# A change to a kernel

A Trainium2 kernel in Tile. Each change is traced through the code before it is run; then its result is given, and at the end why.

## The inputs

The reference program's inputs, by name, type and shape:

~~~text
x: float32 [32, 128, 512]
cond_1024: float32 [32, 512]
L0_cond_ln_g: float32 [512]
L0_cond_ln_b: float32 [512]
L0_cond_Wg: float32 [512, 512]
L0_cond_bg: float32 [512]
L0_cond_Wb: float32 [512, 512]
L0_cond_bb: float32 [512]
L0_cond_Wqkv: float32 [1536, 512]
L0_cond_bqkv: float32 [1536]
L0_cond_Wp: float32 [512, 512]
L0_cond_bp: float32 [512]
L0_cond_W1: float32 [2048, 512]
L0_cond_b1: float32 [2048]
L0_cond_W2: float32 [512, 2048]
L0_cond_b2: float32 [512]
L1_cond_norm1_w: float32 [512]
L1_cond_film1_w: float32 [512, 1024]
L1_cond_film1_b: float32 [1024]
L1_cond_q_w: float32 [512, 512]
L1_cond_q_b: float32 [512]
L1_cond_k_w: float32 [512, 512]
L1_cond_k_b: float32 [512]
L1_cond_v_w: float32 [512, 512]
L1_cond_v_b: float32 [512]
L1_cond_proj_w: float32 [512, 512]
L1_cond_proj_b: float32 [512]
L1_cond_norm2_w: float32 [512]
L1_cond_film2_w: float32 [512, 1024]
L1_cond_film2_b: float32 [1024]
L1_cond_mlp_w1: float32 [512, 2048]
L1_cond_mlp_b1: float32 [2048]
L1_cond_mlp_w2: float32 [2048, 512]
L1_cond_mlp_b2: float32 [512]
~~~

## The kernel

This version passes the check below.

~~~python
from contextlib import ExitStack
import concourse.bass as bass
import concourse.tile as tile
from concourse import mybir
from concourse.bass import ts
from concourse.masks import make_identity
from concourse._compat import with_exitstack
FP = mybir.dt.float32
FR = mybir.dt.float32r
HP = mybir.dt.float16
BF = mybir.dt.bfloat16
AF = mybir.ActivationFunctionType
ALU = mybir.AluOpType
AX = mybir.AxisListType
B, N, D = 32, 128, 512
P = 128
KC = D // P
HEADS, HD = 16, 32
F = 4 * D
FC = F // P
G = 4
NG = B // G
EPS_LN = 1e-5
EPS_RMS = 1e-6
ISD = float(D) ** -0.5
C_BQ0, C_BK0, C_BV0, C_BQ1, C_BK1, C_BV1, C_B1 = range(0, 28, 4)
NCOLS = C_B1 + FC
(R_BG, R_LNG, R_LNB, R_BB, R_SC1, R_SH1, R_N1, R_SC2, R_SH2, R_N2,
 R_BP0, R_BP1, R_B2) = range(13)
PARTS = ((0, 0), (0, 1), (1, 0))
@with_exitstack
def cond_seq_kernel(ctx: ExitStack, tc, x, condT, wcond, w0, w1, wm1, wm2, cols, rows, out):
    nc = tc.nc
    ctx.enter_context(nc.allow_non_contiguous_dma(reason="broadcast rows"))
    const = ctx.enter_context(tc.tile_pool(name="const", bufs=1))
    big = ctx.enter_context(tc.tile_pool(name="big", bufs=18))
    vp = ctx.enter_context(tc.tile_pool(name="vp", bufs=5))
    dp = ctx.enter_context(tc.tile_pool(name="dp", bufs=5))
    pp = ctx.enter_context(tc.tile_pool(name="pp", bufs=8))
    lp = ctx.enter_context(tc.tile_pool(name="lp", bufs=7))
    sm = ctx.enter_context(tc.tile_pool(name="sm", bufs=4))
    dram = ctx.enter_context(tc.tile_pool(name="dram", bufs=1, space=bass.MemoryType.DRAM))
    ps_mm = ctx.enter_context(tc.tile_pool(name="ps_mm", bufs=2, space=bass.MemoryType.PSUM))
    ps_s = ctx.enter_context(tc.tile_pool(name="ps_s", bufs=2, space=bass.MemoryType.PSUM))
    ps_e = ctx.enter_context(tc.tile_pool(name="ps_e", bufs=4, space=bass.MemoryType.PSUM))
    def mm_tile(name):
        return ps_mm.tile([P, D], FP, tag="mm", name=name)
    def s_tile(name):
        return ps_s.tile([P, D], FP, tag="s", name=name)
    def e_bank(name):
        return ps_e.tile([P, D], FP, tag="e", name=name)
    def w_tile(name, dt=FR, shape=(P, KC, D)):
        return big.tile(list(shape), dt, tag="w", name=name)
    def d_tile(name, dt=FR, shape=(P, 2, D)):
        return dp.tile(list(shape), dt, tag="d", name=name)
    def p_tile(name, dt=FP, shape=(P, D)):
        return pp.tile(list(shape), dt, tag="p", name=name)
    def l_tile(name):
        return lp.tile([P, D], FP, tag="l", name=name)
    def r_tile(name):
        return const.tile([P, D], FP, tag="row", bufs=3, name=name)
    def chunks(t, n=KC):
        return t.rearrange("p (c f) -> p c f", c=n)
    def load(t, src):
        nc.sync.dma_start(out=t, in_=src)
        return t
    def row_of(r, n=P, make=p_tile):
        t = make(f"row{r}")
        load(t[:n], rows[r].partition_broadcast(n))
        return t
    ident = const.tile([P, P], FP, name="ident")
    make_identity(nc, ident)
    neghalf = const.tile([P, 1], FP, name="neghalf")
    nc.gpsimd.memset(neghalf, -0.5)
    col = load(const.tile([P, NCOLS], FP, name="col"), cols)
    cT = load(const.tile([P, KC, B], FP, name="cT"), condT)
    def colb(name, o):
        t = p_tile(name, shape=(P, KC, P))
        nc.vector.tensor_copy(t, col[:, o : o + KC, None].to_broadcast([P, KC, P]))
        return t
    def split_sb(pair, sl, src):
        hi, lo = (t[sl] for t in pair)
        nc.vector.tensor_copy(hi, src)
        nc.gpsimd.tensor_tensor(lo, src, hi.bitcast(FP), ALU.subtract)
    def split_ps(pair, sl, ps):
        hi, lo = (t[sl] for t in pair)
        nc.scalar.copy(hi, ps)
        nc.vector.tensor_tensor(lo, ps, hi.bitcast(FP), ALU.subtract)
    def w_pair(name):
        return w_tile(f"{name}h"), w_tile(f"{name}l")
    def d_pair(name):
        t = d_tile(name)
        return t[:, 0], t[:, 1]
    def load_split(name, src):
        pair = w_pair(name)
        for k in range(KC):
            st = load(p_tile(f"{name}s{k}"), src[:, k])
            split_sb(pair, (slice(None), k), st)
        return pair
    def sub(pair, *sl):
        return tuple(t[(slice(None), *sl)] for t in pair)
    def mm3(make, terms, done=None):
        calls = [(a[pa], b[pb]) for a, b in terms for pa, pb in PARTS]
        n = len(calls)
        st = {}
        def call(j):
            if j == 0:
                st["ps"] = make()
            nc.tensor.matmul(st["ps"], *calls[j], start=(j == 0), stop=(j == n - 1))
            if j == n - 1 and done:
                done(st["ps"])
        return [lambda j=j: call(j) for j in range(n)]
    def run(*streams):
        order = sorted(
            ((j + 0.5) / len(s), i, j) for i, s in enumerate(streams) for j in range(len(s))
        )
        for _, i, j in order:
            streams[i][j]()
    mod = [dram.tile([B, D], FP, name=f"mod{j}") for j in range(6)]
    def cond_product(j):
        wc = load(w_tile(f"wc{j}", FP), wcond[:, j])
        ps = mm_tile(f"psc{j}")
        for k in range(KC):
            nc.tensor.matmul(ps[:B], cT[:, k, :], wc[:, k, :], start=(k == 0), stop=(k == KC - 1))
        return ps[:B]
    def cond_l0():
        g = p_tile("cg")[:B]
        a = p_tile("ca")[:B]
        b = p_tile("cb")[:B]
        ps = cond_product(0)
        nc.vector.tensor_tensor(g, ps, row_of(R_BG, B)[:B], ALU.add)
        nc.vector.tensor_tensor(a, g, row_of(R_LNG, B)[:B], ALU.mult)
        nc.sync.dma_start(out=mod[0], in_=a)
        nc.vector.tensor_tensor(g, g, row_of(R_LNB, B)[:B], ALU.mult)
        nc.vector.tensor_tensor(g, g, row_of(R_BB, B)[:B], ALU.add)
        ps = cond_product(1)
        nc.vector.tensor_tensor(b, ps, g, ALU.add)
        nc.sync.dma_start(out=mod[1], in_=b)
    def cond_scale(i, r_sc, r_n):
        a = p_tile(f"ca{i}")[:B]
        ps = cond_product(2 + 2 * i)
        nc.vector.scalar_tensor_tensor(a, ps, 1.0, row_of(r_sc, B)[:B], ALU.add, ALU.add)
        nc.vector.tensor_tensor(a, a, row_of(r_n, B)[:B], ALU.mult)
        nc.sync.dma_start(out=mod[2 + 2 * i], in_=a)
    def cond_shift(i, r_sh):
        b = p_tile(f"cb{i}")[:B]
        ps = cond_product(3 + 2 * i)
        nc.vector.tensor_tensor(b, ps, row_of(r_sh, B)[:B], ALU.add)
        nc.sync.dma_start(out=mod[3 + 2 * i], in_=b)
    def mod_tile(j, b):
        return load(l_tile(f"mod{j}_{b}"), mod[j][b].partition_broadcast(P))
    xs = [[x[ts(b, P), :] for b in range(B)]]
    for n in range(2):
        xs.append([dram.tile([P, D], FP, name=f"xs{n}_{b}") for b in range(B)])
    def load_x(layer, b, tag="x"):
        return load(l_tile(f"{tag}{layer}_{b}"), xs[layer][b])
    def stats_of(name, t, kind):
        st = sm.tile([P, 6], FP, tag="st", name=f"st{name}")
        nc.vector.bn_stats(st, t)
        mv = sm.tile([P, 2], FP, tag="mv", name=f"mv{name}")
        nc.vector.bn_aggr(mv, st)
        v = sm.tile([P, 1], FP, tag="v", name=f"v{name}")
        if kind == "ln":
            nc.vector.tensor_scalar(v, mv[:, 1:2], EPS_LN, None, ALU.add)
        else:
            nc.vector.scalar_tensor_tensor(
                v, mv[:, 0:1], mv[:, 0:1], mv[:, 1:2], ALU.mult, ALU.add
            )
            nc.vector.tensor_scalar(v, v, EPS_RMS, None, ALU.add)
        r = sm.tile([P, 1], FP, tag="r", name=f"r{name}")
        nc.gpsimd.tensor_tensor(r, v, neghalf, ALU.pow)
        return mv[:, 0:1], r
    hs = {}
    def prep(layer, b):
        g, i = divmod(b, G)
        name = f"n{layer}_{b}"
        if i == 0:
            hs[layer, g] = (
                w_pair(name),
                w_tile(f"{name}f", FP) if layer == 1 else None,
                sm.tile([P, G], FP, tag="us", name=f"us{name}") if layer == 1 else None,
            )
        pair, full, us = hs[layer, g]
        X = load_x(layer, b)
        m, r = stats_of(name, X, "rms" if layer else "ln")
        sc, sh = mod_tile(2 * layer, b), mod_tile(2 * layer + 1, b)
        h = p_tile(f"h{name}")
        if layer == 0:
            nc.vector.scalar_tensor_tensor(h, X, m, sc, ALU.subtract, ALU.mult)
            nc.vector.scalar_tensor_tensor(h, h, r, sh, ALU.mult, ALU.add)
        else:
            nc.vector.scalar_tensor_tensor(h, X, r, sc, ALU.mult, ALU.mult)
            nc.vector.tensor_tensor(h, h, sh, ALU.add)
        if layer == 1:
            nc.vector.scalar_tensor_tensor(
                X, h, 1.0, wu, ALU.mult, ALU.mult, accum_out=us[:, i : i + 1]
            )
        def rest():
            ps = s_tile(f"pst{name}")
            for c in range(KC):
                nc.tensor.transpose(ps[:, ts(c, P)], h[:, ts(c, P)], ident)
            split_ps(pair, (slice(None), slice(None), ts(i, P)), chunks(ps))
            if layer == 1:
                nc.scalar.copy(full[:, :, ts(i, P)], chunks(ps))
        return rest
    row0 = r_tile("row0")
    wu = r_tile("wu")
    W0 = {}
    qk, vs, es, os_ = {}, {}, {}, {}
    def l0_row():
        bvb = colb("bvb0", C_BV0)
        pair = d_pair("bvb0s")
        split_sb(pair, (slice(None),), bvb.rearrange("p c f -> p (c f)"))
        bp = row_of(R_BP0)
        def done(ps):
            nc.vector.scalar_tensor_tensor(row0, ps, ISD, bp, ALU.mult, ALU.add)
        run(mm3(
            lambda: mm_tile("psrow0"),
            [(sub(pair, ts(k, P)), sub(W0["p"], k)) for k in range(KC)],
            done,
        ))
    def values0(b):
        g, i = divmod(b, G)
        hT = hs[0, g][0]
        def done(ps):
            v = vp.tile([P, HEADS, 3, HD], BF, tag="v", name=f"v{b}")
            psv = ps.rearrange("p (h d) -> p h d", h=HEADS)
            nc.scalar.copy(v[:, :, 0], psv)
            r = p_tile(f"vr{b}")
            rv = r.rearrange("p (h d) -> p h d", h=HEADS)
            nc.vector.tensor_tensor(rv, psv, v[:, :, 0], ALU.subtract)
            nc.scalar.copy(v[:, :, 1], rv)
            nc.gpsimd.tensor_tensor(v[:, :, 2], rv, v[:, :, 1], ALU.subtract)
            vs[b] = v
        return mm3(
            lambda: mm_tile(f"psv{b}"),
            [(sub(hT, k, ts(i, P)), sub(W0["v"], k)) for k in range(KC)],
            done,
        )
    def qk0(s):
        g, c = divmod(s, KC)
        hT = hs[0, g][0]
        qk[s] = d_tile(f"qk{s}", FP)
        calls = []
        for a, (nm, bias) in enumerate((("q", C_BQ0), ("k", C_BK0))):
            def done(ps, a=a, bias=bias):
                nc.scalar.activation(
                    qk[s][:, a], ps, AF.Identity, bias=col[:, bias + c : bias + c + 1], scale=1.0
                )
            calls += mm3(
                lambda nm=nm: mm_tile(f"ps{nm}{s}"),
                [(sub(W0[nm], k, ts(c, P)), sub(hT, k)) for k in range(KC)],
                done,
            )
        return calls
    def energies(s):
        banks = [e_bank(f"pse{s}_{r}") for r in range(4)]
        es[s] = banks
        q, k = qk[s][:, 0], qk[s][:, 1]
        def call(i, r):
            nc.tensor.matmul(
                banks[r][:, ts(i, P)],
                q[32 * r : 32 * r + 32, ts(i, P)],
                k[32 * r : 32 * r + 32, ts(i, P)],
                start=True, stop=True,
            )
        return [lambda i=i, r=r: call(i, r) for i in range(G) for r in range(4)]
    def softmax0(s):
        banks = es[s]
        total = sm.tile([P, 4, G], FP, tag="total", name=f"total{s}")
        eT = w_tile(f"eT{s}", HP, (P, 4, 2 * G, P))
        for r in range(4):
            nm = sm.tile([P, G], FP, tag="nm", name=f"nm{s}_{r}", bufs=8)
            nc.vector.tensor_reduce(nm, chunks(banks[r]), AX.X, ALU.max, negate=True)
            e = p_tile(f"e{s}_{r}")
            for i in range(G):
                nc.scalar.activation(
                    e[:, ts(i, P)], banks[r][:, ts(i, P)], AF.Exp,
                    bias=nm[:, i : i + 1], scale=1.0, accum_out=total[:, r, i : i + 1],
                )
            e2 = p_tile(f"e2{s}_{r}", HP, (P, 2, D))
            nc.vector.tensor_copy(e2[:, 0], e)
            nc.gpsimd.tensor_tensor(e2[:, 1], e, e2[:, 0], ALU.subtract)
            nc.sync.dma_start_transpose(out=eT[:, r], in_=e2.rearrange("p a f -> p (a f)"))
        inv = sm.tile([P, 4, G], FP, tag="inv", name=f"inv{s}")
        nc.vector.reciprocal(inv, total)
        nc.vector.tensor_scalar(inv, inv, ISD, None, ALU.mult)
        es[s] = eT, inv
    def heads_out(s):
        g, c = divmod(s, KC)
        eT, inv = es.pop(s)
        if c == 0:
            os_[g] = w_tile(f"o{g}", FP)
        o = os_[g]
        for i in range(G):
            name = f"{s}_{i}"
            ps = s_tile(f"pso{name}")
            for r in range(4):
                v = vs[g * G + i][:, 4 * c + r].rearrange("p a d -> p (a d)")
                for a in range(2):
                    nc.tensor.matmul(
                        ps[:, ts(r, 3 * HD)], eT[:, r, a * G + i], v,
                        start=(a == 0), stop=(a == 1),
                    )
            t = sm.tile([P, 4, HD], FP, tag="ot", name=f"ot{name}", bufs=2)
            nc.vector.tensor_reduce(
                t, ps[:, : 4 * 3 * HD].rearrange("p (r a d) -> p r d a", r=4, a=3), AX.X, ALU.add
            )
            nc.gpsimd.tensor_tensor(
                o[:, i, ts(c, P)].rearrange("p (r d) -> p r d", r=4), t,
                inv[:, :, i : i + 1].to_broadcast([P, 4, HD]), ALU.mult,
            )
    def l0_turn(b):
        g, i = divmod(b, G)
        o = os_[g]
        ps = s_tile(f"psot{b}")
        for c in range(KC):
            nc.tensor.transpose(ps[:, ts(c, P)], o[:, i, ts(c, P)], ident)
        oT = d_pair(f"oT{b}")
        split_ps(oT, (slice(None),), ps)
        return oT
    def l0_end(b, oT):
        X = load_x(0, b, "xe")
        sc, sh = mod_tile(0, b), mod_tile(1, b)
        nc.gpsimd.tensor_tensor(X, X, row0, ALU.add)
        def done(ps):
            nc.vector.tensor_tensor(X, ps, X, ALU.add)
            m, r = stats_of(f"e{b}", X, "ln")
            t = p_tile(f"te{b}")
            nc.vector.scalar_tensor_tensor(t, X, m, sc, ALU.subtract, ALU.mult)
            nc.gpsimd.tensor_tensor(X, X, sh, ALU.add)
            nc.vector.scalar_tensor_tensor(X, t, r, X, ALU.mult, ALU.add)
            nc.sync.dma_start(out=xs[1][b], in_=X)
        return mm3(
            lambda: mm_tile(f"psp{b}"),
            [(sub(oT, ts(k, P)), sub(W0["p"], k)) for k in range(KC)],
            done,
        )
    cq = const.tile([P, KC], FP, name="cq")
    W1 = {}
    def l1_wu():
        wqT = load(w_tile("wu_w", FP), w1[:, 0])
        bb = colb("bwu", C_BK1)
        ps = mm_tile("pswu")
        for k in range(KC):
            nc.tensor.matmul(ps, bb[:, k], wqT[:, k], start=(k == 0), stop=(k == KC - 1))
        nc.vector.tensor_copy(wu, ps)
    def l1_product(nm, ja, jb, extra):
        a = load(w_tile(f"w1r{ja}", FP), w1[:, ja])
        bb = load(w_tile(f"w1r{jb}", FP), w1[:, jb])
        pair = w_pair(f"w1{nm}")
        for c in range(KC):
            ps = mm_tile(f"ps{nm}{c}")
            for k in range(KC):
                nc.tensor.matmul(
                    ps, a[:, k, ts(c, P)], bb[:, k], start=(k == 0), stop=(k == KC - 1)
                )
            split_ps(pair, (slice(None), c), ps)
        W1[nm] = pair
        extra(bb)
    def l1_cq(wkT):
        ps = mm_tile("pscq")
        for c in range(KC):
            for k in range(KC):
                nc.tensor.matmul(
                    ps[:, c : c + 1], wkT[:, k, ts(c, P)], col[:, C_BQ1 + k : C_BQ1 + k + 1],
                    start=(k == 0), stop=(k == KC - 1),
                )
        nc.vector.tensor_copy(cq, ps[:, :KC])
    def l1_row(wp):
        bb = colb("brow1", C_BV1)
        ps = mm_tile("psrow1")
        for k in range(KC):
            nc.tensor.matmul(ps, bb[:, k], wp[:, k], start=(k == 0), stop=(k == KC - 1))
        W1["row"] = r_tile("row1")
        nc.vector.tensor_tensor(W1["row"], ps, row_of(R_BP1), ALU.add)
    Ts, V1, S1 = {}, {}, {}
    def keys1(g):
        hT = hs[1, g][0]
        Ts[g] = w_tile(f"T{g}", FP)
        calls = []
        for c in range(KC):
            def done(ps, c=c):
                nc.scalar.activation(
                    Ts[g][:, c], ps, AF.Identity, bias=cq[:, c : c + 1], scale=1.0
                )
            calls += mm3(
                lambda c=c: mm_tile(f"psT{g}_{c}"),
                [(sub(W1["m"], k, ts(c, P)), sub(hT, k)) for k in range(KC)],
                done,
            )
        return calls
    def values1(g):
        hT = hs[1, g][0]
        V1[g] = w_pair(f"V{g}")
        calls = []
        for i in range(G):
            calls += mm3(
                lambda i=i: mm_tile(f"psV{g}_{i}"),
                [(sub(hT, k, ts(i, P)), sub(W1["vp"], k)) for k in range(KC)],
                lambda ps, i=i: split_ps(V1[g], (slice(None), i), ps),
            )
        return calls
    def scores1(g):
        full = hs[1, g][1]
        ps = e_bank(f"pss{g}")
        S1[g] = ps
        def call(i, c):
            nc.tensor.matmul(
                ps[:, ts(i, P)], Ts[g][:, c, ts(i, P)], full[:, c, ts(i, P)],
                start=(c == 0), stop=(c == KC - 1),
            )
        return [lambda i=i, c=c: call(i, c) for i in range(G) for c in range(KC)]
    def softmax1(g):
        ps, us = S1[g], hs[1, g][2]
        nm = sm.tile([P, G], FP, tag="nm", name=f"nm1_{g}", bufs=8)
        nc.vector.tensor_reduce(nm, chunks(ps), AX.X, ALU.max)
        nc.vector.tensor_tensor(nm, nm, us, ALU.add)
        nc.vector.tensor_tensor(nm, us, nm, ALU.subtract)
        nc.vector.tensor_scalar(nm, nm, ISD, None, ALU.mult)
        total = sm.tile([P, G], FP, tag="total", name=f"total1_{g}")
        e = p_tile(f"e1_{g}")
        for i in range(G):
            nc.scalar.activation(
                e[:, ts(i, P)], ps[:, ts(i, P)], AF.Exp,
                bias=nm[:, i : i + 1], scale=ISD, accum_out=total[:, i : i + 1],
            )
        inv = sm.tile([P, G], FP, tag="inv", name=f"inv1_{g}")
        nc.vector.reciprocal(inv, total)
        nc.vector.tensor_tensor(
            chunks(e), chunks(e), inv[:, :, None].to_broadcast([P, G, P]), ALU.mult
        )
        S1[g] = e
    def turn1(g):
        e = S1[g]
        pst = s_tile(f"psaT{g}")
        for i in range(G):
            nc.tensor.transpose(pst[:, ts(i, P)], e[:, ts(i, P)], ident)
        aT = d_pair(f"aT{g}")
        split_ps(aT, (slice(None),), pst)
        S1[g] = aT
    def out1(g, i):
        b = g * G + i
        X = load_x(1, b, "xe")
        nc.gpsimd.tensor_tensor(X, X, W1["row"], ALU.add)
        def done(ps):
            nc.vector.tensor_tensor(X, ps, X, ALU.add)
            nc.sync.dma_start(out=xs[2][b], in_=X)
        run(mm3(
            lambda: e_bank(f"pso1_{b}"),
            [(sub(S1[g], ts(i, P)), sub(V1[g], i))],
            done,
        ))
    def layer2(g, wa, wb, row2, between):
        hT = hs[2, g][0]
        def hidden(f):
            ps = mm_tile(f"psh{g}_{f}")
            run(mm3(
                lambda: ps,
                [(sub(wa[f // 4], k, ts(f % 4, P)), sub(hT, k)) for k in range(KC)],
            ))
            u = p_tile(f"u{g}_{f}")
            nc.scalar.activation(u, ps, AF.Gelu, bias=col[:, C_B1 + f : C_B1 + f + 1], scale=1.0)
            pair = d_pair(f"u{g}_{f}s")
            split_sb(pair, (slice(None),), u)
            return pair
        us = [hidden(0), hidden(1)]
        accs = [e_bank(f"acc{g}_{i}") for i in range(G)]
        for f in range(FC):
            if f + 2 < FC:
                us.append(hidden(f + 2))
            elif f + 2 == FC:
                between()
            for i in range(G):
                for j, (pa, pb) in enumerate(PARTS):
                    nc.tensor.matmul(
                        accs[i], us[f][pa][:, ts(i, P)], wb[f // 4][pb][:, f % 4, :],
                        start=(f == 0 and j == 0), stop=(f == FC - 1 and j == len(PARTS) - 1),
                    )
        for i in range(G):
            b = g * G + i
            X = load_x(2, b, "xe")
            nc.gpsimd.tensor_tensor(X, X, row2, ALU.add)
            nc.vector.tensor_tensor(X, accs[i], X, ALU.add)
            nc.sync.dma_start(out=out[ts(b, P), :], in_=X)
    STEPS = KC * NG
    cond_l0()
    rests = [prep(0, i) for i in range(2)]
    W0["q"] = load_split("w0q", w0[:, 0])
    for i in range(2, G):
        rests.append(prep(0, i))
    W0["k"] = load_split("w0k", w0[:, 1])
    for rest in rests:
        rest()
    W0["v"] = load_split("w0v", w0[:, 2])
    run(qk0(0))
    prep(0, G)()
    W0["p"] = load_split("w0p", w0[:, 3])
    extras = {
        1: l0_row,
        4: l1_wu,
        5: lambda: cond_scale(0, R_SC1, R_N1),
        6: lambda: cond_shift(0, R_SH1),
        7: lambda: cond_scale(1, R_SC2, R_N2),
        8: lambda: cond_shift(1, R_SH2),
    }
    for s in range(STEPS):
        g, c = divmod(s, KC)
        b = s + G + 1
        rest = prep(0, b) if b < B else prep(1, b - B)
        if s + 1 < STEPS:
            run(energies(s), qk0(s + 1))
        else:
            run(energies(s))
        softmax0(s)
        rest()
        if c == 0:
            if g:
                heads_out(s - 1)
            run(values0(g * G))
            run(values0(g * G + 1))
        elif c == 1:
            run(values0(g * G + 2))
            run(values0(g * G + 3))
            heads_out(s - 1)
        else:
            if g:
                for j in range(2):
                    bb = (g - 1) * G + 2 * (c - 2) + j
                    run(l0_end(bb, l0_turn(bb)))
            heads_out(s - 1)
        if s in extras:
            extras[s]()
    l1_product("m", 0, 1, l1_cq)
    heads_out(STEPS - 1)
    l1_product("vp", 2, 3, l1_row)
    for i in range(G):
        bb = (NG - 1) * G + i
        run(l0_end(bb, l0_turn(bb)))
    wa = []
    for g in range(NG):
        if g == 0:
            run(keys1(0))
            run(values1(0))
        run(scores1(g))
        softmax1(g)
        if g + 1 < NG:
            for i in range(G):
                b = (g + 1) * G + i + 1
                if b < B:
                    prep(1, b)()
            run(keys1(g + 1))
        turn1(g)
        if g + 1 < NG:
            run(values1(g + 1))
        for i in range(G):
            out1(g, i)
    for i in range(G):
        prep(2, i)()
    wa = [load_split(f"w2a{q}", wm1[:, q]) for q in range(4)]
    row2 = load(r_tile("row2"), rows[R_B2].partition_broadcast(P))
    wb = [load_split(f"w2b{q}", wm2[:, q]) for q in range(4)]
    for g in range(NG):
        def between(g=g):
            if g + 1 < NG:
                for i in range(G):
                    prep(2, (g + 1) * G + i)()
        layer2(g, wa, wb, row2, between)
def kernel(**inputs):
    import numpy as np
    import concourse.bacc as bacc
    from concourse.bass_utils import run_bass_kernel_spmd
    a = {k: np.asarray(v) for k, v in inputs.items()}
    def by_parts(*ws):
        w = np.concatenate(ws, axis=1)
        k, m = w.shape
        return w.reshape(k // P, P, m // D, D).transpose(1, 2, 0, 3)
    def chunked(v):
        return v.reshape(-1, P).T
    wqkv = a["L0_cond_Wqkv"].reshape(D, 3, D)
    bqkv = a["L0_cond_bqkv"].reshape(D, 3)
    f1b, f2b = a["L1_cond_film1_b"], a["L1_cond_film2_b"]
    cols = np.concatenate(
        [
            chunked(v)
            for v in (
                bqkv[:, 0], bqkv[:, 1], bqkv[:, 2],
                a["L1_cond_q_b"], a["L1_cond_k_b"], a["L1_cond_v_b"], a["L1_cond_mlp_b1"],
            )
        ],
        axis=1,
    )
    rows = np.stack(
        [
            a["L0_cond_bg"], a["L0_cond_ln_g"], a["L0_cond_ln_b"], a["L0_cond_bb"],
            f1b[:D], f1b[D:], a["L1_cond_norm1_w"], f2b[:D], f2b[D:], a["L1_cond_norm2_w"],
            a["L0_cond_bp"], a["L1_cond_proj_b"], a["L1_cond_mlp_b2"],
        ]
    )
    feeds = {
        "x": a["x"].reshape(B * N, D),
        "condT": a["cond_1024"].reshape(B, KC, P).transpose(2, 1, 0),
        "wcond": by_parts(
            a["L0_cond_Wg"].T, a["L0_cond_Wb"].T, a["L1_cond_film1_w"], a["L1_cond_film2_w"]
        ),
        "w0": by_parts(wqkv[:, 0].T, wqkv[:, 1].T, wqkv[:, 2].T, a["L0_cond_Wp"].T),
        "w1": by_parts(
            a["L1_cond_q_w"].T, a["L1_cond_k_w"].T, a["L1_cond_v_w"].T, a["L1_cond_proj_w"]
        ),
        "wm1": by_parts(a["L1_cond_mlp_w1"]),
        "wm2": a["L1_cond_mlp_w2"].reshape(4, KC, P, D).transpose(2, 0, 1, 3),
        "cols": cols,
        "rows": rows,
    }
    nc = bacc.Bacc("TRN2", target_bir_lowering=False, num_devices=1, dynamic_dma_scratch_size=4096)
    arrays, args = {}, []
    for name, v in feeds.items():
        v = np.ascontiguousarray(v)
        arrays[f"in_{name}"] = v
        args.append(
            nc.dram_tensor(
                f"in_{name}", v.shape, mybir.dt.from_np(v.dtype), kind="ExternalInput"
            ).ap()
        )
    args.append(nc.dram_tensor("out_dram", (B * N, D), FP, kind="ExternalOutput").ap())
    with tile.TileContext(nc) as tc:
        cond_seq_kernel(tc, *args)
    r = run_bass_kernel_spmd(nc, [arrays], core_ids=[0])
    return r.results[0]["out_dram"].reshape(B, N, D)
~~~

## The check

Each version is built for the chip and then run in the instruction-level simulator with its race detector on. The run must end, and the outputs must be finite and agree with the reference within bounds. A version can fail by a data race, a semaphore race, a deadlock, NaN or inf, wrong values, a read of memory that it has not written, or a refusal by the build. The simulator fills memory that was never written with NaN and refuses most reads of bytes that still belong to an earlier tile. Tile gives a tile its slot at its first write; tiles of one tag take their slots in the order in which the code first writes them, while other ready work may be reordered; a deadlock over slots is found when the kernel is built.

## Change 1, to the kernel above

~~~diff
--- before.py
+++ after.py
@@ -33,8 +33,7 @@
     nc = tc.nc
     ctx.enter_context(nc.allow_non_contiguous_dma(reason="broadcast rows"))
     const = ctx.enter_context(tc.tile_pool(name="const", bufs=1))
-    big = ctx.enter_context(tc.tile_pool(name="big", bufs=18))
-    vp = ctx.enter_context(tc.tile_pool(name="vp", bufs=5))
+    big = ctx.enter_context(tc.tile_pool(name="big", bufs=20))
     dp = ctx.enter_context(tc.tile_pool(name="dp", bufs=5))
     pp = ctx.enter_context(tc.tile_pool(name="pp", bufs=8))
     lp = ctx.enter_context(tc.tile_pool(name="lp", bufs=7))
@@ -223,7 +222,9 @@
         g, i = divmod(b, G)
         hT = hs[0, g][0]
         def done(ps):
-            v = vp.tile([P, HEADS, 3, HD], BF, tag="v", name=f"v{b}")
+            if b % 2 == 0:
+                vs[b] = w_tile(f"v{b}", BF, (P, 2, HEADS, 3, HD))
+            v = vs[b // 2 * 2][:, b % 2]
             psv = ps.rearrange("p (h d) -> p h d", h=HEADS)
             nc.scalar.copy(v[:, :, 0], psv)
             r = p_tile(f"vr{b}")
@@ -231,7 +232,6 @@
             nc.vector.tensor_tensor(rv, psv, v[:, :, 0], ALU.subtract)
             nc.scalar.copy(v[:, :, 1], rv)
             nc.gpsimd.tensor_tensor(v[:, :, 2], rv, v[:, :, 1], ALU.subtract)
-            vs[b] = v
         return mm3(
             lambda: mm_tile(f"psv{b}"),
             [(sub(hT, k, ts(i, P)), sub(W0["v"], k)) for k in range(KC)],
@@ -292,17 +292,19 @@
         if c == 0:
             os_[g] = w_tile(f"o{g}", FP)
         o = os_[g]
-        for i in range(G):
-            name = f"{s}_{i}"
-            ps = s_tile(f"pso{name}")
-            for r in range(4):
-                v = vs[g * G + i][:, 4 * c + r].rearrange("p a d -> p (a d)")
-                for a in range(2):
-                    nc.tensor.matmul(
-                        ps[:, ts(r, 3 * HD)], eT[:, r, a * G + i], v,
-                        start=(a == 0), stop=(a == 1),
-                    )
-            t = sm.tile([P, 4, HD], FP, tag="ot", name=f"ot{name}", bufs=2)
+        st = {}
+        def call(i, r, j):
+            if r == 0 and j == 0:
+                st[i] = s_tile(f"pso{s}_{i}")
+            ps = st[i]
+            b = g * G + i
+            v = vs[b // 2 * 2][:, b % 2, 4 * c + r].rearrange("p a d -> p (a d)")
+            nc.tensor.matmul(
+                ps[:, ts(r, 3 * HD)], eT[:, r, j * G + i], v, start=(j == 0), stop=(j == 1)
+            )
+            if r < 3 or j == 0:
+                return
+            t = sm.tile([P, 4, HD], FP, tag="ot", name=f"ot{s}_{i}", bufs=2)
             nc.vector.tensor_reduce(
                 t, ps[:, : 4 * 3 * HD].rearrange("p (r a d) -> p r d a", r=4, a=3), AX.X, ALU.add
             )
@@ -310,6 +312,10 @@
                 o[:, i, ts(c, P)].rearrange("p (r d) -> p r d", r=4), t,
                 inv[:, :, i : i + 1].to_broadcast([P, 4, HD]), ALU.mult,
             )
+        return [
+            lambda i=i, r=r, j=j: call(i, r, j)
+            for i in range(G) for r in range(4) for j in range(2)
+        ]
     def l0_turn(b):
         g, i = divmod(b, G)
         o = os_[g]
@@ -384,22 +390,27 @@
                 nc.scalar.activation(
                     Ts[g][:, c], ps, AF.Identity, bias=cq[:, c : c + 1], scale=1.0
                 )
-            calls += mm3(
+            calls.append(mm3(
                 lambda c=c: mm_tile(f"psT{g}_{c}"),
                 [(sub(W1["m"], k, ts(c, P)), sub(hT, k)) for k in range(KC)],
                 done,
-            )
+            ))
         return calls
     def values1(g):
         hT = hs[1, g][0]
-        V1[g] = w_pair(f"V{g}")
         calls = []
         for i in range(G):
-            calls += mm3(
+            def done(ps, i=i):
+                if i % 2 == 0:
+                    V1[g, "t"] = w_tile(f"V{g}_{i}", FR, (P, 2, 2, D))
+                t = V1[g, "t"]
+                V1[g, i] = t[:, i % 2, 0], t[:, i % 2, 1]
+                split_ps(V1[g, i], (slice(None),), ps)
+            calls.append(mm3(
                 lambda i=i: mm_tile(f"psV{g}_{i}"),
                 [(sub(hT, k, ts(i, P)), sub(W1["vp"], k)) for k in range(KC)],
-                lambda ps, i=i: split_ps(V1[g], (slice(None), i), ps),
-            )
+                done,
+            ))
         return calls
     def scores1(g):
         full = hs[1, g][1]
@@ -446,11 +457,9 @@
         def done(ps):
             nc.vector.tensor_tensor(X, ps, X, ALU.add)
             nc.sync.dma_start(out=xs[2][b], in_=X)
-        run(mm3(
-            lambda: e_bank(f"pso1_{b}"),
-            [(sub(S1[g], ts(i, P)), sub(V1[g], i))],
-            done,
-        ))
+        return mm3(
+            lambda: e_bank(f"pso1_{b}"), [(sub(S1[g], ts(i, P)), V1[g, i])], done
+        )
     def layer2(g, wa, wb, row2, between):
         hT = hs[2, g][0]
         def hidden(f):
@@ -469,8 +478,7 @@
         for f in range(FC):
             if f + 2 < FC:
                 us.append(hidden(f + 2))
-            elif f + 2 == FC:
-                between()
+            between(f)
             for i in range(G):
                 for j, (pa, pb) in enumerate(PARTS):
                     nc.tensor.matmul(
@@ -493,8 +501,9 @@
     for rest in rests:
         rest()
     W0["v"] = load_split("w0v", w0[:, 2])
+    rest = prep(0, G)
     run(qk0(0))
-    prep(0, G)()
+    rest()
     W0["p"] = load_split("w0p", w0[:, 3])
     extras = {
         1: l0_row,
@@ -504,67 +513,86 @@
         7: lambda: cond_scale(1, R_SC2, R_N2),
         8: lambda: cond_shift(1, R_SH2),
     }
+    rest = prep(0, G + 1)
     for s in range(STEPS):
         g, c = divmod(s, KC)
-        b = s + G + 1
-        rest = prep(0, b) if b < B else prep(1, b - B)
+        b = s + G + 2
+        nrest = prep(0, b) if b < B else prep(1, b - B)
         if s + 1 < STEPS:
             run(energies(s), qk0(s + 1))
         else:
             run(energies(s))
         softmax0(s)
         rest()
-        if c == 0:
-            if g:
-                heads_out(s - 1)
-            run(values0(g * G))
-            run(values0(g * G + 1))
-        elif c == 1:
-            run(values0(g * G + 2))
-            run(values0(g * G + 3))
-            heads_out(s - 1)
-        else:
-            if g:
-                for j in range(2):
-                    bb = (g - 1) * G + 2 * (c - 2) + j
-                    run(l0_end(bb, l0_turn(bb)))
-            heads_out(s - 1)
+        rest = nrest
+        pv = heads_out(s - 1) if s else []
+        for j in range(2):
+            half = pv[:16] if j == 0 else pv[16:]
+            half = [] if j == 0 else pv
+            if c < 2:
+                run(values0(g * G + 2 * c + j), half)
+            elif g:
+                bb = (g - 1) * G + 2 * (c - 2) + j
+                run(l0_end(bb, l0_turn(bb)), half)
+            else:
+                run(half)
         if s in extras:
             extras[s]()
     l1_product("m", 0, 1, l1_cq)
-    heads_out(STEPS - 1)
+    rest()
+    run(heads_out(STEPS - 1))
     l1_product("vp", 2, 3, l1_row)
+    rest = prep(1, 2)
     for i in range(G):
         bb = (NG - 1) * G + i
         run(l0_end(bb, l0_turn(bb)))
+    rest()
+    prep(1, 3)()
+    rest = prep(1, 4)
     wa = []
-    for g in range(NG):
-        if g == 0:
-            run(keys1(0))
-            run(values1(0))
-        run(scores1(g))
-        softmax1(g)
-        if g + 1 < NG:
-            for i in range(G):
-                b = (g + 1) * G + i + 1
-                if b < B:
-                    prep(1, b)()
-            run(keys1(g + 1))
-        turn1(g)
-        if g + 1 < NG:
-            run(values1(g + 1))
+    def prep_next(b):
+        nonlocal rest
+        rest()
+        rest = prep(1, b) if b < B else prep(2, b - B)
+    for g in range(-1, NG):
+        n = g + 1
+        K = keys1(n) if n < NG else [[]] * 4
+        V = values1(n) if n < NG else [[]] * 4
+        if g >= 0:
+            run(scores1(g), K[0])
+            softmax1(g)
+        else:
+            run(K[0])
+        b = (g + 2) * G
+        run(K[1])
+        prep_next(b + 1)
+        run(K[2])
+        prep_next(b + 2)
+        run(K[3])
+        if g >= 0:
+            turn1(g)
         for i in range(G):
-            out1(g, i)
-    for i in range(G):
-        prep(2, i)()
-    wa = [load_split(f"w2a{q}", wm1[:, q]) for q in range(4)]
+            run(V[i])
+            if i in (0, 2):
+                prep_next(b + 3 + i // 2)
+            if g >= 0:
+                run(out1(g, i))
+        if 2 <= g < 5:
+            wa.append(load_split(f"w2a{g-2}", wm1[:, g - 2]))
+    wa.append(load_split("w2a3", wm1[:, 3]))
     row2 = load(r_tile("row2"), rows[R_B2].partition_broadcast(P))
     wb = [load_split(f"w2b{q}", wm2[:, q]) for q in range(4)]
+    rest2 = {}
     for g in range(NG):
-        def between(g=g):
-            if g + 1 < NG:
-                for i in range(G):
-                    prep(2, (g + 1) * G + i)()
+        def between(f, g=g):
+            if g + 1 == NG:
+                return
+            b = (g + 1) * G
+            i, q = divmod(f, 3)
+            if i < G and q == 0:
+                rest2[i] = prep(2, b + i)
+            if i < G and q == 2:
+                rest2[i]()
         layer2(g, wa, wb, row2, between)
 def kernel(**inputs):
     import numpy as np
~~~

### Trace

1. The hunks in order:
   - Pools: `big` 18→20 slots, `vp` removed.
   - `values0`: two batches share a `w` tile `[P, 2, HEADS, 3, HD]` BF16. The even batch creates it, and batch b fills half `b % 2`.
   - `heads_out`: returns 32 lambdas (i, r, j) instead of issuing. PSUM tag `s` and tile `ot` are created inside.
   - `keys1`/`values1`: lists of streams. V moves to `w` tiles `[P, 2, 2, D]`, one per two batches.
   - `out1`: returns its calls.
   - `layer2`: `between(f)` on every f.
   - Prologue and main loop: `prep` runs one batch further ahead, with `rest` delayed a step. `heads_out(s - 1)` is merged into the j == 1 `run` of the step.
   - Layer 1: pipelined through `prep_next`, with `wa` loaded inside. Layer 2: `rest2`.

2. Space, in bytes per partition:
   - `big` 20×8192 = 163840.
   - `dp` 5×4096 = 20480.
   - `pp` 8×2048 = 16384.
   - `lp` 7×2048 = 14336.
   - `const`: 512 + 32 + 160 + 512 + 3×2048 + 32 = 7392.
   - `sm`: st, mv, v, r, us at 4×32 each = 640; total and inv 256 each; nm 256; ot 1024; together 2432.
   - Sum 224864. The partition has 224 KiB, and `dynamic_dma_scratch_size=4096` leaves about 225,100. It fits by about 250. The old sum was 223840.
   - The new tiles fit the 8192-byte slot: v is 2·16·3·32·2 = 6144, V is 2·2·512·4 = 8192.

3. Are 20 slots enough in layer 0?
   - Middle trip c == 1: W0 8, hs of g and g+1 4, o of two groups 2, v 2, eT 2 = 18.
   - c == 0: 8 + 4 + one o + 3 v + 2 eT = 18. An extra's `wc` makes at most 19.
   - At s = 27, layer 1's hs brings three tiles while group 7's two remain: 8 + 2 + 3 + 2 + 2 + 2 = 19.
   - At s = 31, W0 q, k and v are finished, so the new hs[1,1] has room. No cycle appears.

4. Batch numbers.
   - In the loop b = s + 6, so s = 26..31 preps layer 1 batches 0..5.
   - After the loop come `prep(1, 2)`, `prep(1, 3)` and `prep(1, 4)` again. Is data lost?
   - Batches 2 and 3 rewrite hs[1,0] with the same values. `prep(1, 4)` has i == 0 and replaces hs[1,1] by fresh tiles, dropping batch 5's column.
   - For g = -1, b = 4, so `prep_next` takes 5, 6, 7 and 8, which fills columns 1..3 of the fresh tiles. `keys1(1)` is built at g = 0, after the rest of 7 has run (inside `prep_next(8)`). The repetition is wasteful but restores the data.
   - Layer 2 behaves alike: 4..8 are prepped at the end, then `between` remakes hs[2,1].

5. Layer 1 and 2 slots.
   - Tightest is g = 5: W1 4, wa 6, T6 1, hs6 3, hs7 3, V5 2, first V6 tile 1 = 20.
   - The second V6 tile is written at i = 2, after `out1(5, 1)` has read the last of V5's first tile, so still 20.
   - Layer 2: wa 8 + wb 8 + hs 2 + next hs 2 = 20. Both counts sit exactly at the pool size and close.

6. Is each V half written before use? `out1(g, i)` reads `V1[g, i]`, but `run(V[i])` in the same iteration belongs to n = g+1. It stores keys `(n, i)`, so group g's entries stand from the iteration before. The rolling `V1[g, "t"]` is set at even i and reused at odd i. Closed.

7. The merged streams: does `heads_out` read v after v is written?
   - Position in `run` is (j + 0.5)/len.
   - The `half` lines end as `half = [] if j == 0 else pv`, so all 32 calls go into the j == 1 run.
   - s = 0: `pv` is `[]`. `values0(0)` and `values0(1)` write both halves of vs[0].
   - s = 1 (g = 0, c = 1), j == 0: `values0(2)` creates vs[2] and writes half 0.
   - s = 1, j == 1: `run(values0(0*4 + 2*1 + 1 = 3), heads_out(0))`. `values0(3)` has 4·3 = 12 calls, and its `done` runs in call 11 at 11.5/12 = 0.958.
   - `heads_out(0)` has 32 calls. Batch i uses calls 8i..8i+7, so i = 3 uses 24..31, at 24.5/32 = 0.766 up to 31.5/32 = 0.984.
   - Call 24 executes `v = vs[b // 2 * 2][:, b % 2, 4 * c + r]` with b = 3, which is vs[2][:, 1, 0], then the matmul on it.
   - The only writers of vs[2][:, 1] are the copies and the subtraction in batch 3's `done`, placed at 0.958. Calls 24..30 (up to 0.953) come before it in program order. Only call 31 follows.

8. Could something still order those reads behind the write? The dependencies come from code order: a read traced before the write gets no read-after-write edge, and the write instead waits for the read. The Python lookup does not fail either, because `vs[2]` was set by batch 2. So matmuls 24..30 take their moving operand from bytes of the tile that nobody has written: NaN fill or an earlier `w` tile's leftovers. In the old code `heads_out(s - 1)` stood after both `run(values0(...))` calls at c == 1.

9. Other trips.
   - s = 5: `heads_out(4)` merged with `values0(7)` reads vs[6][:, 1] early in the same way. This repeats in every group.
   - c == 0: `heads_out(4g - 1)` reads the previous group's v, complete; the new group's v uses other dictionary keys.
   - c ≥ 2 has no v write. There `l0_turn` of group g−1 reads o of g−1, while the merged `heads_out` writes o of g.

10. PSUM for the merges: `pso` uses tag `s` with two slots, `psv` tag `mm`, and each `pso` is finished before the next begins. Per column range the pair of matmuls with start at j == 0 stays consecutive within its bank, apart from matmuls into other banks, so accumulation is intact. No bank conflict arises.

11. Weighing: space and slots are tight but close, and the repeated preps restore their data. The fault of step 7 is certain on every schedule and is met at s = 1. Seven matmuls read the second half of the shared v tile before batch 3's values exist. NaN further on would only be a consequence; the forecast is a read of memory that was never written or still holds an earlier tile's data.

Verdict before the run: it reads memory that it has not written, or goes out of bounds (chance of passing: 3 in 100).

### Result

The version read memory that it had not written, or went out of bounds.

~~~text
RuntimeError: Attempt to read data for sbuf tensor v2_737 (id: 151) accessed memory that's uninitialized
~~~

## Trying a fix

Step 7 found this fault. `v2_737` is the tile `v2` of `vs[2]`, whose second half batch 3 fills in `done` at 0.958, behind calls 24 to 30 of `heads_out(0)`. At `c == 1`, the repair must trace `values0` wholly before `half`.

~~~diff
--- before.py
+++ after.py
@@ -531,5 +531,7 @@
             half = [] if j == 0 else pv
             if c < 2:
-                run(values0(g * G + 2 * c + j), half)
+                run(values0(g * G + 2 * c + j), [] if c else half)
+                if c:
+                    run(half)
             elif g:
                 bb = (g - 1) * G + 2 * (c - 2) + j
~~~

At `c == 1`, all 32 calls now follow both `done` calls, so every read of v has its write before it; at `c == 0` the merge stays, on the previous group's finished tiles. No tile is added: the trip still holds 18 or 19 of 20 `w` slots. The first fault may have hidden another in the layer 1 pipeline, whose count reaches 20 exactly, but recounting its batches and slots shows none, so a pass is likely. Chance of passing: 88 in 100.

The patched version passed the check.

The patched version passed the check; it was not run on a chip. The patch cures the fault, with more order than needed. "must trace `values0` wholly before `half`" is too strong: calls 0 to 23 of `half` read batches finished earlier, so their overlap at `c == 1` is given up. "18 or 19" is false at s = 1, which holds 17. The dead line `half = pv[:16] if j == 0 else pv[16:]` remains.

## Why change 1 failed

Dependencies follow traced order, so a read traced ahead of its write gets no edge from it. Sharing one tile between two batches leaves each half to its own `done`, and interleaving by position can put a consumer's call ahead of that. The first kernel was protected because `heads_out(s - 1)` stood after both `run(values0(...))` calls at c == 1.

A chip (not run) would be harmed too: the matmuls would multiply by leftover bytes.

The trace in hindsight. The forecast was right, and steps 7 and 8 decided it. Recounted and holding: 12 and 32 calls, seven early matmuls, 224864 bytes with about 250 spare, 19 slots at s = 27, 20 slots at g = 5, layer 1 batches 0 to 5 prepped in the loop. The failing run already showed that the kernel builds, so the space and slot counts of steps 2, 3 and 5 met no refusal or build-time deadlock. It did not test the values behind the repeated preps of step 4; the patched version keeps those preps, and its outputs agree with the reference. The trace named no second fault, and none showed.

To carry over. When two call streams are interleaved by relative position, compute the position of the producer's final call, where its `done` writes, and of the consumer's first read of that batch. Sharing a tile between two batches does not make its second half ready with the first.
